# A change to a kernel

A Trainium2 kernel in raw Bass. Each change is traced through the code before it is run; then its result is given, and at the end why.

## The inputs

From the reference program:

~~~python
kernel_name = 'mk_cond_resid_d1_seqx_r4_d7d879'
_drawn_inputs = setup_inputs
def setup_inputs(seed: int=0):
    np.random.seed(seed)
    _w = jnp.asarray
    def _rec_inputs():
        import jax
        import jax.numpy as jnp
        _rk = jax.random.key(seed)
        x = -0.0005207 + 1.001 * jax.random.normal(jax.random.fold_in(_rk, 1), (16, 256, 256), jnp.float32)
        _lenS = 256 - jax.random.randint(jax.random.fold_in(_rk, 7), (16,), 0, max(1, 256 // 4) + 1, jnp.int32)
        _lenS2 = 256 - jax.random.randint(jax.random.fold_in(_rk, 8), (16,), 0, max(1, 256 // 4) + 1, jnp.int32)
        fside_Bx8_0 = jax.random.uniform(jax.random.fold_in(_rk, 11), (16, 8), jnp.float32, 0.0, 0.556406)
        condB_sharedgateprob = jax.random.uniform(jax.random.fold_in(_rk, 12), (16,), jnp.float32, 0.0, 0.794948)
        return (x, fside_Bx8_0, condB_sharedgateprob)
    x, fside_Bx8_0, condB_sharedgateprob = _rec_inputs()
    def _L0_cond_setup():
        import jax, jax.numpy as jnp
        import numpy as np
        E, B, S, D, F = (8, 2, 256, 256, 1024)
        key = jax.random.key(seed)
        ks = jax.random.split(key, 9)
        sc_d = 1.0 / np.sqrt(D)
        sc_f = 1.0 / np.sqrt(F)
        hidden_states = jax.random.normal(ks[0], (B, S, D), dtype=jnp.float32)
        gating_probs = jax.nn.softmax(jax.random.normal(ks[1], (B, E), dtype=jnp.float32), axis=-1)
        shared_gate_prob = jax.nn.sigmoid(jax.random.normal(ks[2], (B, 1), dtype=jnp.float32))
        Wg = jax.random.normal(ks[3], (E, D, F), dtype=jnp.float32) * sc_d
        Wu = jax.random.normal(ks[4], (E, D, F), dtype=jnp.float32) * sc_d
        Wd = jax.random.normal(ks[5], (E, F, D), dtype=jnp.float32) * sc_f
        Sg = jax.random.normal(ks[6], (D, F), dtype=jnp.float32) * sc_d
        Su = jax.random.normal(ks[7], (D, F), dtype=jnp.float32) * sc_d
        Sd = jax.random.normal(ks[8], (F, D), dtype=jnp.float32) * sc_f
        return {'hidden_states': hidden_states, 'gating_probs': gating_probs, 'shared_gate_prob': shared_gate_prob, 'Wg': Wg, 'Wu': Wu, 'Wd': Wd, 'Sg': Sg, 'Su': Su, 'Sd': Sd}
    _L0_cond_all = _L0_cond_setup()
    _L0_cond_in = {k: v for k, v in _L0_cond_all.items() if k in ('Wg', 'Wu', 'Wd', 'Sg', 'Su', 'Sd')}
    del _L0_cond_all
    return {'x': x, 'fside_Bx8_0': fside_Bx8_0, 'condB_sharedgateprob': condB_sharedgateprob, 'L0_cond_Wg': _L0_cond_in['Wg'], 'L0_cond_Wu': _L0_cond_in['Wu'], 'L0_cond_Wd': _L0_cond_in['Wd'], 'L0_cond_Sg': _L0_cond_in['Sg'], 'L0_cond_Su': _L0_cond_in['Su'], 'L0_cond_Sd': _L0_cond_in['Sd']}
def setup_inputs(seed=0):
    import zlib
    import numpy as np
    out = dict(_drawn_inputs(seed))
    spreads = {}
    factors = {}
    for name, (base, spread) in spreads.items():
        noise = np.random.default_rng([zlib.crc32(name.encode()), seed]).standard_normal(out[name].shape)
        drawn = base * np.exp(spread * noise) if base else spread * noise
        out[name] = jnp.asarray(drawn.astype(out[name].dtype))
    for name, factor in factors.items():
        out[name] = (out[name] * factor).astype(out[name].dtype)
    return out
~~~

## The kernel

This version passes the check below. Lines that stand in the diff are not repeated here, as marked.

~~~python
from contextlib import ExitStack
import concourse.bass as bass
from concourse import mybir
F32 = mybir.dt.float32
F32R = mybir.dt.float32r
ALU = mybir.AluOpType
# ... lines 7 to 324 stand in the diff
                nc.vector.tensor_copy(coef[:, ROUTED * BATCH :], shared_sb[:]).then_inc(coef_steps, 1)
                dve.wait_ge(coef_steps, 2)
# ... lines 327 to 373 stand in the diff
    from concourse.bass_utils import run_bass_kernel_spmd
    batch, seq, d = x.shape
    routed, _, f = L0_cond_Wg.shape
    tiles, dc, chunks = batch * seq // TOKENS, d // P, f // P
    xT = np.ascontiguousarray(np.asarray(x).reshape(tiles, TOKENS, dc, P).transpose(0, 3, 2, 1))
    def up(a):
        return a.reshape(-1, dc, P, chunks, P).transpose(0, 3, 2, 1, 4).reshape(-1, chunks, P, d)
    def down(a):
        return a.reshape(-1, chunks, P, d)
    w = np.concatenate(
        [
            np.concatenate([up(np.asarray(g)), up(np.asarray(u)), down(np.asarray(dn))], axis=3)
            for g, u, dn in ((L0_cond_Wg, L0_cond_Wu, L0_cond_Wd), (L0_cond_Sg, L0_cond_Su, L0_cond_Sd))
        ]
    )
    arrays = {
        "xT": xT,
        "w": np.ascontiguousarray(w),
        "probs": np.ascontiguousarray(fside_Bx8_0),
        "shared_gate": np.ascontiguousarray(condB_sharedgateprob),
    }
    nc = bacc.Bacc("TRN2", target_bir_lowering=False, num_devices=1)
    args = [nc.dram_tensor(n, a.shape, mybir.dt.from_np(a.dtype), kind="ExternalInput").ap() for n, a in arrays.items()]
    out = nc.dram_tensor("outT", xT.shape, F32, kind="ExternalOutput").ap()
    moe_kernel(nc, *args, out)
    r = run_bass_kernel_spmd(nc, [arrays], core_ids=[0])
    got = r.results[0]["outT"]
    return np.ascontiguousarray(got.transpose(0, 3, 2, 1)).reshape(batch, seq, d)
~~~

## The check

Each version is built for the chip and then run in the instruction-level simulator with its race detector on. The run must end, and the outputs must be finite and agree with the reference within bounds. A version can fail by a data race, a semaphore race, a deadlock, NaN or inf, wrong values, a read of memory that it has not written, or a refusal by the build. The simulator fills memory that was never written with NaN and refuses most reads of bytes that still belong to an earlier tile.

## Change 1, to the kernel above

~~~diff
--- before.py
+++ after.py
@@ -7,318 +7,407 @@
 ACT = mybir.ActivationFunctionType
 P = 128
 TOKENS = 512
-S_BUFS = 2
-H_BUFS = 4
+SLOTS = 4
+AHEAD = 2
+A11, A12, S3, A22, D0, D1, S1, S2, S4 = range(9)
+A21 = S3
+FORMS = 9
+RAW_FORMS = 6
+B11, T1, B21, T2, B22, T3, T4 = range(7)
+X_FORMS = 7
+X_AT = {0: (B11,), 1: (T1,), 2: (B21,), 3: (T2,), 4: (B22,), 5: (T3, T4)}
 def moe_kernel(nc, xT, w, probs, shared_gate, out):
     TILES, _, DC, _ = xT.shape
     EXPERTS, CHUNKS, _, W_COLS = w.shape
     BATCH, ROUTED = probs.shape
-    D = DC * P
     HALVES = BATCH // TILES
     SEQ = TOKENS // HALVES
-    assert EXPERTS == ROUTED + 1 and W_COLS == 3 * D and TILES % 2 == 0 and HALVES * TILES == BATCH
-    UNITS = TILES * CHUNKS
-    PAIRS = (TILES - 2) // 2
-    FREED = 2
-    LEAD = 3
-    GATE = slice(0, D)
-    REST = slice(D, 3 * D)
+    GROUPS = TILES // 2
+    PER = EXPERTS * CHUNKS
+    LAST = GROUPS * PER - 1
+    assert EXPERTS == ROUTED + 1 and W_COLS == RAW_FORMS * P and DC == 2 and TILES % 2 == 0
+    assert CHUNKS == 8 and HALVES * TILES == BATCH
     with ExitStack() as ctx:
         def sb(name, shape, dt=F32):
             return ctx.enter_context(nc.sbuf_tensor(name, shape, dt))
         def sem(name):
             return ctx.enter_context(nc.semaphore(name))
         acc = sb("acc", [P, TILES, DC, TOKENS])
-        x_hi = sb("x_hi", [P, TILES, DC, TOKENS], F32R)
-        x_lo = sb("x_lo", [P, TILES, DC, TOKENS], F32R)
-        w_raw = sb("w_raw", [P, CHUNKS, W_COLS])
-        w_hi = sb("w_hi", [P, CHUNKS, W_COLS], F32R)
-        w_lo = sb("w_lo", [P, CHUNKS, W_COLS], F32R)
-        silu = sb("silu", [P, S_BUFS, TOKENS])
-        h = sb("h", [P, S_BUFS, TOKENS])
-        h_hi = sb("h_hi", [P, H_BUFS, TOKENS], F32R)
-        h_lo = sb("h_lo", [P, H_BUFS, TOKENS], F32R)
+        x_sum = sb("x_sum", [P, 4, TOKENS])
+        x_hi = sb("x_hi", [P, 2, X_FORMS, TOKENS], F32R)
+        x_lo = sb("x_lo", [P, 2, X_FORMS, TOKENS], F32R)
+        w_raw = sb("w_raw", [P, SLOTS, FORMS * P])
+        w_hi = sb("w_hi", [P, SLOTS, FORMS * P], F32R)
+        w_lo = sb("w_lo", [P, SLOTS, FORMS * P], F32R)
+        tap_p1 = sb("tap_p1", [P, TOKENS])
+        tap_p5 = sb("tap_p5", [P, TOKENS])
+        tap_u2 = sb("tap_u2", [P, TOKENS])
+        gate = sb("gate", [P, 2, TOKENS])
+        up1 = sb("up1", [P, TOKENS])
+        silu = sb("silu", [P, 2, TOKENS])
+        h = sb("h", [P, 2, TOKENS])
+        h_hi = sb("h_hi", [P, 2, TOKENS], F32R)
+        h_lo = sb("h_lo", [P, 2, TOKENS], F32R)
         probs_sb = sb("probs_sb", [P, BATCH, ROUTED])
         shared_sb = sb("shared_sb", [P, BATCH])
         routed_part = sb("routed_part", [P, BATCH])
         coef = sb("coef", [P, EXPERTS * BATCH])
         warm = sb("warm", [P, 1])
-        gate_ps = ctx.enter_context(nc.psum_tensor("gate_ps", [P, 2, TOKENS], F32))
-        up_ps = ctx.enter_context(nc.psum_tensor("up_ps", [P, 2, TOKENS], F32))
+        chain_ps = ctx.enter_context(nc.psum_tensor("chain_ps", [P, 2, TOKENS], F32))
+        p2_ps = ctx.enter_context(nc.psum_tensor("p2_ps", [P, TOKENS], F32))
+        p53_ps = ctx.enter_context(nc.psum_tensor("p53_ps", [P, TOKENS], F32))
         down_ps = ctx.enter_context(nc.psum_tensor("down_ps", [P, 2, DC, TOKENS], F32))
-        w0_gate_loaded = sem("w0_gate_loaded")
-        x0_loaded = [sem(f"x0_loaded{c}") for c in range(DC)]
-        w_loaded = [sem(f"w_loaded{k}") for k in range(CHUNKS)]
-        x_loaded = [sem(f"x_loaded{t}") for t in range(1, TILES)]
+        x_loaded = [[sem(f"x_loaded{t}{c}") for c in range(DC)] for t in range(2)]
+        pair_loaded = [sem(f"pair{g}_loaded") for g in range(1, GROUPS)]
+        w_loaded = [sem(f"w_loaded{s}") for s in range(SLOTS)]
         gates_loaded = sem("gates_loaded")
         stored = sem("stored")
+        w_sums = sem("w_sums")
         w_hi_done = sem("w_hi_done")
-        w_split = sem("w_split")
-        w0_gate_hi_done = sem("w0_gate_hi_done")
-        w0_gate_split = sem("w0_gate_split")
-        x0_hi_done = [sem(f"x0_hi_done{c}") for c in range(DC)]
-        x0_split = sem("x0_split")
+        w_lo_done = sem("w_lo_done")
+        x_sums = sem("x_sums")
         x_hi_done = sem("x_hi_done")
-        x_split = sem("x_split")
-        gate_done = sem("gate_done")
-        up_done = sem("up_done")
-        down_done = sem("down_done")
-        silu_done = sem("silu_done")
-        prod_done = sem("prod_done")
-        h_hi_done = sem("h_hi_done")
-        h_split = sem("h_split")
-        tile_added = sem("tile_added")
-        last_sums = sem("last_sums")
-        last_added = sem("last_added")
+        x_lo_done = sem("x_lo_done")
+        p1_done = sem("p1_done")
+        p2_done = sem("p2_done")
+        p3_done = sem("p3_done")
+        p4_done = sem("p4_done")
+        p5_done = sem("p5_done")
+        p6_done = sem("p6_done")
+        p7_done = sem("p7_done")
+        down_done = [sem(f"down{t}_done") for t in range(2)]
+        p1_tapped = sem("p1_tapped")
+        p5_tapped = sem("p5_tapped")
+        u2_tapped = sem("u2_tapped")
+        silu_done = [sem(f"silu{t}_done") for t in range(2)]
+        h_hi_done = [sem(f"h{t}_hi_done") for t in range(2)]
+        gate0_done = sem("gate0_done")
+        gate1_done = sem("gate1_done")
+        up1_done = sem("up1_done")
+        h0_done = sem("h0_done")
+        h1_done = sem("h1_done")
+        h_lo_done = [sem(f"h{t}_lo_done") for t in range(2)]
+        added = [sem(f"added{t}") for t in range(2)]
         coef_steps = sem("coef_steps")
         warm_set = sem("warm_set")
         warmed = sem("warmed")
         block = ctx.enter_context(nc.Block())
+        def after(engine, signal, count):
+            if not isinstance(count, int) or count > 0:
+                engine.wait_ge(signal, count)
         @block.sync
         def _(sp):
             def load_weights(e, k):
-                sp.dma_start(w_raw[:, k, :], w[e, k]).then_inc(w_loaded[k], 16)
-            def load_tokens(t):
-                sp.dma_start(acc[:, t], xT[t]).then_inc(x_loaded[t - 1], 16)
-            sp.dma_start(acc[:, 0, 0, :], xT[0, :, 0, :]).then_inc(x0_loaded[0], 16)
-            sp.dma_start(w_raw[:, 0, GATE], w[0, 0, :, GATE]).then_inc(w0_gate_loaded, 16)
-            for c in range(1, DC):
-                sp.dma_start(acc[:, 0, c, :], xT[0, :, c, :]).then_inc(x0_loaded[c], 16)
-            sp.dma_start(w_raw[:, 0, REST], w[0, 0, :, REST]).then_inc(w_loaded[0], 16)
-            for k in range(1, CHUNKS):
+                sp.dma_start(w_raw[:, k % SLOTS, 0 : RAW_FORMS * P], w[e, k]).then_inc(w_loaded[k % SLOTS], 16)
+            def store(g):
+                for t in range(2):
+                    sp.wait_ge(added[t], g + 1)
+                    sp.dma_start(out[2 * g + t], acc[:, 2 * g + t]).then_inc(stored, 16)
+            def load_x(t, c):
+                sp.dma_start(acc[:, t, c, :], xT[t, :, c, :]).then_inc(x_loaded[t][c], 16)
+            load_x(0, 0)
+            load_weights(0, 0)
+            load_x(1, 0)
+            load_x(0, 1)
+            load_x(1, 1)
+            for k in range(1, SLOTS):
                 load_weights(0, k)
-            for t in range(1, TILES):
-                load_tokens(t)
-            with sp.Fori(1, EXPERTS) as e:
-                for k in range(CHUNKS):
-                    sp.wait_ge(w_split, (e - 1) * CHUNKS + k + 1)
-                    sp.dma_start(
-                        w_raw[:, k, :], w[bass.ds(e, 1), k, :, :].rearrange("a p c -> (a p) c")
-                    ).then_inc(w_loaded[k], 16)
-            with sp.Fori(0, TILES - 1) as t:
-                sp.wait_ge(tile_added, (EXPERTS - 1) * TILES + 1 + t)
-                sp.dma_start(
-                    out[bass.ds(t, 1)].rearrange("a p c n -> (a p) c n"),
-                    acc[:, bass.ds(t, 1)].rearrange("p a c n -> p (a c) n"),
-                ).then_inc(stored, 16)
-            for c in range(DC):
-                sp.wait_ge(last_added, c + 1)
-                sp.dma_start(out[TILES - 1, :, c, :], acc[:, TILES - 1, c, :]).then_inc(stored, 16)
-            sp.wait_ge(stored, 16 * (TILES - 1 + DC))
+            for t in range(2, TILES):
+                sp.dma_start(acc[:, t], xT[t]).then_inc(pair_loaded[t // 2 - 1], 16)
+            for g in range(GROUPS):
+                for k in range(SLOTS if g == 0 else 0, CHUNKS):
+                    sp.wait_ge(w_lo_done, g * PER + k - SLOTS + 1)
+                    load_weights(0, k)
+                if g > 0:
+                    store(g - 1)
+                with sp.Fori(1, EXPERTS) as e:
+                    for k in range(CHUNKS):
+                        sp.wait_ge(w_lo_done, g * PER + e * CHUNKS + k - SLOTS + 1)
+                        sp.dma_start(
+                            w_raw[:, k % SLOTS, 0 : RAW_FORMS * P],
+                            w[bass.ds(e, 1), k, :, :].rearrange("a p c -> (a p) c"),
+                        ).then_inc(w_loaded[k % SLOTS], 16)
+            store(GROUPS - 1)
+            sp.wait_ge(stored, 16 * TILES)
         @block.gpsimd
         def _(pool):
+            def cols(first, last):
+                return slice(first * P, (last + 1) * P)
+            def weight_sums(n, s):
+                raw = w_raw[:, s]
+                def step(dst, a, b, op):
+                    nc.gpsimd.tensor_tensor(raw[:, cols(dst, dst)], raw[:, cols(a, a)], raw[:, cols(b, b)], op).then_inc(
+                        w_sums, 1
+                    )
+                step(S1, A21, A22, ALU.add)
+                step(S3, A11, A21, ALU.subtract)
+                pool.wait_ge(w_sums, 4 * n + 1)
+                step(S2, S1, A11, ALU.subtract)
+                pool.wait_ge(w_sums, 4 * n + 3)
+                step(S4, A12, S2, ALU.subtract)
+            def weight_lo(n, s):
+                pool.wait_ge(w_hi_done, n + 1)
+                for part in range(3):
+                    c = cols(3 * part, 3 * part + 2)
+                    ins = nc.gpsimd.tensor_tensor(
+                        w_lo[:, s, c], w_raw[:, s, c], w_hi[:, s, c].bitcast(F32), ALU.subtract
+                    )
+                ins.then_inc(w_lo_done, 1)
+            def x_source(g, form):
+                t, c = {B11: (0, 0), B21: (0, 1), B22: (1, 1)}[form]
+                return acc[:, 2 * g + t, c, :]
+            def x_form(g, form):
+                x = [[acc[:, 2 * g + t, c, :] for t in range(2)] for c in range(DC)]
+                if form == T1:
+                    pool.wait_ge(x_lo_done, X_FORMS * g)
+                    nc.gpsimd.tensor_tensor(x_sum[:, 0], x[0][1], x[0][0], ALU.subtract).then_inc(x_sums, 1)
+                elif form == T2:
+                    pool.wait_ge(x_sums, 4 * g + 1)
+                    nc.gpsimd.tensor_tensor(x_sum[:, 1], x[1][1], x_sum[:, 0], ALU.subtract).then_inc(x_sums, 1)
+                elif form == T3:
+                    nc.gpsimd.tensor_tensor(x_sum[:, 2], x[1][1], x[0][1], ALU.subtract).then_inc(x_sums, 1)
+                elif form == T4:
+                    pool.wait_ge(x_sums, 4 * g + 2)
+                    nc.gpsimd.tensor_tensor(x_sum[:, 3], x[1][0], x_sum[:, 1], ALU.subtract).then_inc(x_sums, 1)
+            def x_form_lo(g, form):
+                src = {T1: 0, T2: 1, T3: 2, T4: 3}.get(form)
+                full = x_source(g, form) if src is None else x_sum[:, src]
+                pool.wait_ge(x_hi_done, X_FORMS * g + form + 1)
+                nc.gpsimd.tensor_tensor(
+                    x_lo[:, g % 2, form], full, x_hi[:, g % 2, form].bitcast(F32), ALU.subtract
+                ).then_inc(x_lo_done, 1)
+            def w_arrived(n, s, uses):
+                pool.wait_ge(w_loaded[s], 16 * uses)
             pool.dma_start(probs_sb[:], probs.partition_broadcast(P)).then_inc(gates_loaded, 16)
             pool.dma_start(shared_sb[:], shared_gate.partition_broadcast(P)).then_inc(gates_loaded, 16)
-            for t in range(1, TILES):
-                pool.wait_ge(x_loaded[t - 1], 16)
-                nc.gpsimd.tensor_copy(x_hi[:, t], acc[:, t]).then_inc(x_hi_done, 1)
-                pool.wait_ge(x_hi_done, t)
-                nc.gpsimd.tensor_tensor(
-                    x_lo[:, t], acc[:, t], x_hi[:, t].bitcast(F32), ALU.subtract
-                ).then_inc(x_split, 1)
+            w_arrived(0, 0, 1)
+            weight_sums(0, 0)
+            for g in range(GROUPS):
+                def steady(e, k, new_x=False):
+                    n = g * PER + e * CHUNKS + k
+                    s = (k + 1) % SLOTS
+                    if not isinstance(n, int) or n < LAST:
+                        w_arrived(n + 1, s, g * PER // SLOTS + e * (CHUNKS // SLOTS) + (k + 1) // SLOTS + 1)
+                        weight_sums(n + 1, s)
+                    if new_x:
+                        for form in X_AT.get(k, ()):
+                            x_form(g + 1, form)
+                    weight_lo(n, k % SLOTS)
+                    if new_x:
+                        for form in X_AT.get(k - AHEAD, ()):
+                            x_form_lo(g + 1, form)
+                if g + 1 < GROUPS:
+                    pool.wait_ge(pair_loaded[g], 32)
+                for k in range(CHUNKS):
+                    steady(0, k, new_x=g + 1 < GROUPS)
+                last_group = g == GROUPS - 1
+                with pool.Fori(1, EXPERTS - 1 if last_group else EXPERTS) as e:
+                    for k in range(CHUNKS):
+                        steady(e, k)
+                if last_group:
+                    for k in range(CHUNKS):
+                        steady(EXPERTS - 1, k)
         @block.tensor
         def _(pe):
-            def product(out_ps, k, cols, moving_hi, moving_lo, start, stop):
-                nc.tensor.matmul(out_ps, w_hi[:, k, cols], moving_hi, start=start, stop=False)
-                nc.tensor.matmul(out_ps, w_hi[:, k, cols], moving_lo, start=False, stop=False)
-                return nc.tensor.matmul(out_ps, w_lo[:, k, cols], moving_hi, start=False, stop=stop)
-            def tile_x(t):
-                if isinstance(t, int):
-                    return [(x_hi[:, t, c, :], x_lo[:, t, c, :]) for c in range(DC)]
-                return [
-                    tuple(x[:, bass.ds(t, 1), c, :].rearrange("p a n -> p (a n)") for x in (x_hi, x_lo))
-                    for c in range(DC)
-                ]
-            def first_gate():
-                g = gate_ps[:, 0, :]
+            def product(bank, s, form, hi, lo, start, stop, goes_on=False):
+                c = slice(form * P, (form + 1) * P)
+                on = dict(skip_group_check=goes_on)
+                nc.tensor.matmul(bank, w_hi[:, s, c], hi, start=start, stop=False, **on)
+                nc.tensor.matmul(bank, w_hi[:, s, c], lo, start=False, stop=False, **on)
+                return nc.tensor.matmul(bank, w_lo[:, s, c], hi, start=False, stop=stop, **on)
+            def down(g, k, t, start, stop):
                 for c in range(DC):
-                    cols = slice(c * P, (c + 1) * P)
-                    if c == 0:
-                        pe.wait_ge(w0_gate_hi_done, 1)
-                    pe.wait_ge(x0_hi_done[c], 1)
-                    nc.tensor.matmul(g, w_hi[:, 0, cols], x_hi[:, 0, c, :], start=(c == 0), stop=False)
-                    pe.wait_ge(x0_split, c + 1)
-                    nc.tensor.matmul(g, w_hi[:, 0, cols], x_lo[:, 0, c, :], start=False, stop=False)
-                pe.wait_ge(w0_gate_split, 1)
-                for c in range(DC):
-                    cols = slice(c * P, (c + 1) * P)
-                    last = nc.tensor.matmul(g, w_lo[:, 0, cols], x_hi[:, 0, c, :], start=False, stop=(c == DC - 1))
-                last.then_inc(gate_done, 1)
-            def gate_up(e, T, k, x, wait_banks=True, only_up=False):
-                pe.wait_ge(w_split, e * CHUNKS + k + 1)
-                sides = ((gate_ps, 0, gate_done, silu_done), (up_ps, D, up_done, prod_done))
-                for ps, column0, done, used in sides[1:] if only_up else sides:
-                    if wait_banks:
-                        pe.wait_ge(used, T * CHUNKS + k - 1)
-                    for c in range(DC):
-                        cols = slice(column0 + c * P, column0 + (c + 1) * P)
-                        last = product(ps[:, k % 2, :], k, cols, *x[c], start=(c == 0), stop=(c == DC - 1))
-                    last.then_inc(done, 1)
-            def down(T, k, parity, very_last=False):
-                pe.wait_ge(h_split, T * CHUNKS + k + 1)
-                for c in range(DC):
-                    cols = slice(2 * D + c * P, 2 * D + (c + 1) * P)
                     last = product(
-                        down_ps[:, parity, c, :], k, cols, h_hi[:, k % H_BUFS, :], h_lo[:, k % H_BUFS, :],
-                        start=(k == 0), stop=(k == CHUNKS - 1),
+                        down_ps[:, t, c, :], k % SLOTS, D0 + c, h_hi[:, t, :], h_lo[:, t, :], start, stop
                     )
-                    if very_last and c < DC - 1:
-                        last.then_inc(last_sums, 1)
-                last.then_inc(down_done, 1)
-            def tile(e, T, parity, x, following, wait_x=None, wait_added=True, next_expert=None):
+                last.then_inc(down_done[t], 1)
+            def unit(g, e, k, first=False):
+                n = g * PER + e * CHUNKS + k
+                s = k % SLOTS
+                chain = chain_ps[:, k % 2, :]
+                def x(form):
+                    if first:
+                        pe.wait_ge(x_lo_done, X_FORMS * g + form + 1)
+                    return x_hi[:, g % 2, form, :], x_lo[:, g % 2, form, :]
+                before = (g, k - 1) if k > 0 or not first else (g - 1, CHUNKS - 1)
+                opens = e == 0 and k == 1 if isinstance(e, int) else False
+                closes = first
+                pe.wait_ge(w_lo_done, n + 1)
+                after(pe, h0_done, n - 1)
+                product(chain, s, A11, *x(B11), start=True, stop=True).then_inc(p1_done, 1)
+                after(pe, gate1_done, n)
+                product(p53_ps[:], s, S1, *x(T1), start=True, stop=True).then_inc(p5_done, 1)
+                after(pe, gate0_done, n)
+                product(p2_ps[:], s, A12, *x(B21), start=True, stop=True).then_inc(p2_done, 1)
+                pe.wait_ge(p1_tapped, n + 1)
+                product(chain, s, S2, *x(T2), start=False, stop=True, goes_on=True).then_inc(p6_done, 1)
+                if not isinstance(n, int) or n > 0:
+                    pe.wait_ge(h_lo_done[1], n)
+                    if opens and g > 0:
+                        pe.wait_ge(added[1], g)
+                    down(before[0], (k - 1) % CHUNKS, 1, start=opens, stop=closes)
+                pe.wait_ge(p5_tapped, n + 1)
+                product(p53_ps[:], s, S4, *x(B22), start=False, stop=True, goes_on=True).then_inc(p3_done, 1)
+                pe.wait_ge(u2_tapped, n + 1)
+                product(chain, s, S3, *x(T3), start=False, stop=True, goes_on=True).then_inc(p7_done, 1)
+                if not isinstance(n, int) or n > 0:
+                    pe.wait_ge(h_lo_done[0], n)
+                    if opens and g > 0:
+                        pe.wait_ge(added[0], g)
+                    down(before[0], (k - 1) % CHUNKS, 0, start=opens, stop=closes)
+                pe.wait_ge(up1_done, n + 1)
+                product(chain, s, A22, *x(T4), start=False, stop=True, goes_on=True).then_inc(p4_done, 1)
+            for g in range(GROUPS):
                 for k in range(CHUNKS):
-                    down(T, k, parity)
-                    if k < CHUNKS - 2:
-                        gate_up(e, T, k + 2, x)
-                        continue
-                    if k == CHUNKS - 2 and wait_x is not None:
-                        pe.wait_ge(x_split, wait_x)
-                    if k == CHUNKS - 2 and wait_added:
-                        pe.wait_ge(tile_added, T)
-                    gate_up(e if next_expert is None else next_expert, T + 1, k + 2 - CHUNKS, following)
-            def last_tile(e, T, parity, x):
-                for k in range(CHUNKS):
-                    if k == CHUNKS - 3:
-                        gate_up(e, T, CHUNKS - 1, x)
-                    down(T, k, parity, very_last=(k == CHUNKS - 1))
-                    if k < CHUNKS - 3:
-                        gate_up(e, T, k + 2, x)
-            def pairs_of(e):
-                with pe.Fori(0, PAIRS) as q:
-                    t = 2 * q + 1
-                    T = e * TILES + t
-                    xs = [tile_x(t), tile_x(t + 1), tile_x(t + 2)]
-                    tile(e, T, 1, xs[0], xs[1], wait_x=t + 1)
-                    tile(e, T + 1, 0, xs[1], xs[2], wait_x=t + 2)
-            last_t = TILES - 1
-            first_gate()
-            gate_up(0, 0, 0, tile_x(0), wait_banks=False, only_up=True)
-            gate_up(0, 0, 1, tile_x(0), wait_banks=False)
-            tile(0, 0, 0, tile_x(0), tile_x(1), wait_x=1, wait_added=False)
-            with pe.Fori(0, EXPERTS - 1) as e:
-                pairs_of(e)
-                tile(e, e * TILES + last_t, 1, tile_x(last_t), tile_x(0), next_expert=e + 1)
-                tile(e + 1, (e + 1) * TILES, 0, tile_x(0), tile_x(1))
-            pairs_of(EXPERTS - 1)
-            last_tile(EXPERTS - 1, (EXPERTS - 1) * TILES + last_t, 1, tile_x(last_t))
+                    unit(g, 0, k, first=(k == 0))
+                with pe.Fori(1, EXPERTS) as e:
+                    for k in range(CHUNKS):
+                        unit(g, e, k)
+            for t in (1, 0):
+                pe.wait_ge(h_lo_done[t], LAST + 1)
+                down(GROUPS - 1, CHUNKS - 1, t, start=False, stop=True)
         @block.scalar
         def _(act):
-            def split_weights(e, k, down_unit=None):
-                act.wait_ge(w_loaded[k], (e + 1) * 16)
-                if down_unit is not None:
-                    act.wait_ge(down_done, down_unit + 1)
-                nc.scalar.copy(w_hi[:, k, :], w_raw[:, k, :]).then_inc(w_hi_done, 1)
-            def unit(T, k, first=False):
-                n = T * CHUNKS + k
-                act.wait_ge(gate_done, n + 1)
-                if not (first and k < S_BUFS):
-                    act.wait_ge(prod_done, n + 1 - S_BUFS)
-                nc.scalar.activation(silu[:, k % S_BUFS, :], gate_ps[:, k % 2, :], ACT.Silu).then_inc(silu_done, 1)
-                act.wait_ge(prod_done, n + 1)
-                if not (first and k < H_BUFS):
-                    act.wait_ge(down_done, n + 1 - H_BUFS)
-                nc.scalar.copy(h_hi[:, k % H_BUFS, :], h[:, k % S_BUFS, :]).then_inc(h_hi_done, 1)
-            def tile(T, first=False, splits=None):
-                for k in range(CHUNKS):
-                    unit(T, k, first)
-                    if splits is not None:
-                        splits(k)
-            def first_splits(k):
-                if k + LEAD < CHUNKS:
-                    split_weights(0, k + LEAD)
-            def late_splits(e, T_last):
-                def at(k):
-                    c = k + CHUNKS - FREED
-                    if c < CHUNKS:
-                        split_weights(e, c, T_last * CHUNKS + c)
-                return at
-            def early_splits(e, T_last):
-                def at(k):
-                    c = k - FREED
-                    if c >= 0:
-                        split_weights(e, c, T_last * CHUNKS + c)
-                return at
-            def pairs_of(e):
-                with act.Fori(0, PAIRS) as q:
-                    T = e * TILES + 2 * q + 1
-                    tile(T)
-                    tile(T + 1)
-            last_t = TILES - 1
+            def weight_hi(n, s):
+                act.wait_ge(w_sums, 4 * (n + 1))
+                after(act, down_done[0], n - SLOTS + 1)
+                nc.scalar.copy(w_hi[:, s, :], w_raw[:, s, :]).then_inc(w_hi_done, 1)
+            def x_form_hi(g, form):
+                src = {T1: 0, T2: 1, T3: 2, T4: 3}.get(form)
+                if src is None:
+                    t, c = {B11: (0, 0), B21: (0, 1), B22: (1, 1)}[form]
+                    full = acc[:, 2 * g + t, c, :]
+                    if g == 0:
+                        act.wait_ge(x_loaded[t][c], 16)
+                    else:
+                        act.wait_ge(pair_loaded[g - 1], 32)
+                else:
+                    full = x_sum[:, src]
+                    act.wait_ge(x_sums, 4 * g + src + 1)
+                after(act, p4_done, (g - 1) * PER)
+                nc.scalar.copy(x_hi[:, g % 2, form], full).then_inc(x_hi_done, 1)
+            def h_hi_of(t, n, done):
+                act.wait_ge(done, n + 1)
+                after(act, down_done[t], n)
+                nc.scalar.copy(h_hi[:, t], h[:, t]).then_inc(h_hi_done[t], 1)
+            def unit(g, e, k, new_x=False):
+                n = g * PER + e * CHUNKS + k
+                first = isinstance(n, int) and n == 0
+                act.wait_ge(p1_done, n + 1)
+                after(act, gate0_done, n)
+                nc.scalar.copy(tap_p1[:], chain_ps[:, k % 2, :]).then_inc(p1_tapped, 1)
+                act.wait_ge(p5_done, n + 1)
+                after(act, up1_done, n)
+                nc.scalar.copy(tap_p5[:], p53_ps[:]).then_inc(p5_tapped, 1)
+                if not first:
+                    h_hi_of(0, n - 1, h0_done)
+                act.wait_ge(p6_done, n + 1)
+                after(act, gate1_done, n)
+                nc.scalar.copy(tap_u2[:], chain_ps[:, k % 2, :]).then_inc(u2_tapped, 1)
+                act.wait_ge(gate0_done, n + 1)
+                after(act, h0_done, n)
+                nc.scalar.activation(silu[:, 0], gate[:, 0], ACT.Silu).then_inc(silu_done[0], 1)
+                if not isinstance(n, int) or n + AHEAD <= LAST:
+                    weight_hi(n + AHEAD, (k + AHEAD) % SLOTS)
+                if new_x:
+                    for form in X_AT.get(k, ()):
+                        x_form_hi(g + 1, form)
+                act.wait_ge(gate1_done, n + 1)
+                after(act, h1_done, n)
+                nc.scalar.activation(silu[:, 1], gate[:, 1], ACT.Silu).then_inc(silu_done[1], 1)
+                h_hi_of(1, n, h1_done)
             act.wait_ge(warm_set, 1)
             nc.scalar.activation(warm[:], warm[:], ACT.Silu).then_inc(warmed, 1)
-            act.wait_ge(w0_gate_loaded, 16)
-            nc.scalar.copy(w_hi[:, 0, GATE], w_raw[:, 0, GATE]).then_inc(w0_gate_hi_done, 1)
-            for c in range(1, DC):
-                act.wait_ge(x0_loaded[c], 16)
-                nc.scalar.copy(x_hi[:, 0, c, :], acc[:, 0, c, :]).then_inc(x0_hi_done[c], 1)
-            act.wait_ge(w_loaded[0], 16)
-            nc.scalar.copy(w_hi[:, 0, REST], w_raw[:, 0, REST]).then_inc(w_hi_done, 1)
-            for k in range(1, LEAD):
-                split_weights(0, k)
-            tile(0, first=True, splits=first_splits)
-            with act.Fori(0, EXPERTS - 1) as e:
-                pairs_of(e)
-                T_last = e * TILES + last_t
-                tile(T_last, splits=early_splits(e + 1, T_last))
-                tile(T_last + 1, splits=late_splits(e + 1, T_last))
-            pairs_of(EXPERTS - 1)
-            tile((EXPERTS - 1) * TILES + last_t)
+            x_form_hi(0, B11)
+            weight_hi(0, 0)
+            for form in range(1, X_FORMS):
+                x_form_hi(0, form)
+            weight_hi(1, 1)
+            for g in range(GROUPS):
+                for k in range(CHUNKS):
+                    unit(g, 0, k, new_x=g + 1 < GROUPS)
+                last_group = g == GROUPS - 1
+                with act.Fori(1, EXPERTS - 1 if last_group else EXPERTS) as e:
+                    for k in range(CHUNKS):
+                        unit(g, e, k)
+                if last_group:
+                    for k in range(CHUNKS):
+                        unit(g, EXPERTS - 1, k)
+            h_hi_of(0, LAST, h0_done)
         @block.vector
         def _(dve):
-            def split_weights(e, k):
-                dve.wait_ge(w_hi_done, e * CHUNKS + k + 1)
-                nc.vector.tensor_tensor(
-                    w_lo[:, k, :], w_raw[:, k, :], w_hi[:, k, :].bitcast(F32), ALU.subtract
-                ).then_inc(w_split, 1)
-            def add_tile(T, t, parity, half):
-                if half == 0:
-                    dve.wait_ge(down_done, (T + 1) * CHUNKS)
-                s = slice(half * SEQ, (half + 1) * SEQ)
-                if isinstance(t, int):
-                    a = acc[:, t, :, s]
+            def coef_of(g, e, t, half):
+                c = e * BATCH + (2 * g + t) * HALVES + half
+                return coef[:, c : c + 1] if isinstance(c, int) else coef[:, bass.ds(c, 1)]
+            def half_of(half):
+                return slice(half * SEQ, (half + 1) * SEQ)
+            def h0(g, e, k, n):
+                dve.wait_ge(p4_done, n + 1)
+                dve.wait_ge(silu_done[0], n + 1)
+                after(dve, h_hi_done[0], n)
+                after(dve, h_lo_done[0], n)
+                for half in range(HALVES):
+                    s = half_of(half)
+                    ins = nc.vector.scalar_tensor_tensor(
+                        h[:, 0, s], silu[:, 0, s], coef_of(g, e, 0, half), chain_ps[:, k % 2, s], ALU.mult, ALU.mult
+                    )
+                ins.then_inc(h0_done, 1)
+            def h1(g, e, n):
+                dve.wait_ge(silu_done[1], n + 1)
+                dve.wait_ge(up1_done, n + 1)
+                after(dve, h_lo_done[1], n)
+                for half in range(HALVES):
+                    s = half_of(half)
+                    ins = nc.vector.scalar_tensor_tensor(
+                        h[:, 1, s], silu[:, 1, s], coef_of(g, e, 1, half), up1[:, s], ALU.mult, ALU.mult
+                    )
+                ins.then_inc(h1_done, 1)
+            def h_lo_of(t, n):
+                dve.wait_ge(h_hi_done[t], n + 1)
+                after(dve, down_done[t], n)
+                nc.vector.tensor_tensor(h_lo[:, t], h[:, t], h_hi[:, t].bitcast(F32), ALU.subtract).then_inc(
+                    h_lo_done[t], 1
+                )
+            def gate0(n):
+                dve.wait_ge(p2_done, n + 1)
+                dve.wait_ge(p1_tapped, n + 1)
+                after(dve, silu_done[0], n)
+                nc.vector.tensor_tensor(gate[:, 0], tap_p1[:], p2_ps[:], ALU.add).then_inc(gate0_done, 1)
+            def gate1(n):
+                dve.wait_ge(p3_done, n + 1)
+                dve.wait_ge(u2_tapped, n + 1)
+                after(dve, silu_done[1], n)
+                nc.vector.tensor_tensor(gate[:, 1], tap_u2[:], p53_ps[:], ALU.add).then_inc(gate1_done, 1)
+            def up_of_1(n, k):
+                dve.wait_ge(p7_done, n + 1)
+                dve.wait_ge(p5_tapped, n + 1)
+                after(dve, h1_done, n)
+                nc.vector.tensor_tensor(up1[:], tap_p5[:], chain_ps[:, k % 2, :], ALU.add).then_inc(up1_done, 1)
+            def add(g, t, n):
+                dve.wait_ge(down_done[t], n + 1)
+                a = acc[:, 2 * g + t]
+                nc.vector.tensor_tensor(a, down_ps[:, t], a, ALU.add).then_inc(added[t], 1)
+            def unit(g, e, k):
+                n = g * PER + e * CHUNKS + k
+                if isinstance(e, int) and e == 0 and k == 0:
+                    before = (g - 1, EXPERTS - 1, CHUNKS - 1)
+                elif k == 0:
+                    before = (g, e - 1, CHUNKS - 1)
                 else:
-                    a = acc[:, bass.ds(t, 1), :, s].rearrange("p a c n -> p (a c) n")
-                c = T * HALVES + half
-                c = coef[:, c : c + 1] if isinstance(c, int) else coef[:, bass.ds(c, 1)]
-                ins = nc.vector.scalar_tensor_tensor(a, down_ps[:, parity, :, s], c, a, ALU.mult, ALU.add)
-                if half == HALVES - 1:
-                    ins.then_inc(tile_added, 1)
-            def unit(T, k, first=False, between=None):
-                n = T * CHUNKS + k
-                dve.wait_ge(up_done, n + 1)
-                dve.wait_ge(silu_done, n + 1)
-                if not (first and k < S_BUFS):
-                    dve.wait_ge(h_split, n + 1 - S_BUFS)
-                nc.vector.tensor_tensor(
-                    h[:, k % S_BUFS, :], silu[:, k % S_BUFS, :], up_ps[:, k % 2, :], ALU.mult
-                ).then_inc(prod_done, 1)
-                if between is not None:
-                    between()
-                dve.wait_ge(h_hi_done, n + 1)
-                nc.vector.tensor_tensor(
-                    h_lo[:, k % H_BUFS, :], h[:, k % S_BUFS, :], h_hi[:, k % H_BUFS, :].bitcast(F32), ALU.subtract
-                ).then_inc(h_split, 1)
-            def tile(T, parity, previous=None, first=False, splits=None):
-                for k in range(CHUNKS):
-                    between = None
-                    if previous is not None and 1 <= k <= HALVES:
-                        def between(half=k - 1):
-                            add_tile(T - 1, previous, 1 - parity, half)
-                    unit(T, k, first, between)
-                    if splits is not None:
-                        splits(k)
-            def first_splits(k):
-                if k + LEAD < CHUNKS:
-                    split_weights(0, k + LEAD)
-            def late_splits(e):
-                return lambda k: split_weights(e, k + CHUNKS - FREED) if k < FREED else None
-            def early_splits(e):
-                return lambda k: split_weights(e, k - FREED) if k >= FREED else None
-            def pairs_of(e):
-                with dve.Fori(0, PAIRS) as q:
-                    T = e * TILES + 2 * q + 1
-                    tile(T, 1, previous=2 * q)
-                    tile(T + 1, 0, previous=2 * q + 1)
+                    before = (g, e, k - 1)
+                closes = before[0] != g
+                if before[0] >= 0:
+                    h0(*before, n - 1)
+                    h_lo_of(1, n - 1)
+                gate0(n)
+                if before[0] >= 0:
+                    h_lo_of(0, n - 1)
+                gate1(n)
+                up_of_1(n, k)
+                h1(g, e, n)
+                if closes and before[0] >= 0:
+                    for t in (1, 0):
+                        add(before[0], t, n - 1)
             def coefficients():
                 dve.wait_ge(gates_loaded, 32)
                 nc.vector.tensor_scalar(routed_part[:], shared_sb[:], -1.0, 1.0, ALU.mult, ALU.add).then_inc(coef_steps, 1)
@@ -327,47 +416,44 @@
                 for e in range(ROUTED):
                     nc.vector.tensor_tensor(coef[:, e * BATCH : (e + 1) * BATCH], probs_sb[:, :, e], routed_part[:], ALU.mult).then_inc(coef_steps, 1)
                 dve.wait_ge(coef_steps, 2 + ROUTED)
-            last_t = TILES - 1
+            def first_x():
+                x = [[acc[:, t, c, :] for t in range(2)] for c in range(DC)]
+                def lo(form, full):
+                    dve.wait_ge(x_hi_done, form + 1)
+                    nc.vector.tensor_tensor(
+                        x_lo[:, 0, form], full, x_hi[:, 0, form].bitcast(F32), ALU.subtract
+                    ).then_inc(x_lo_done, 1)
+                dve.wait_ge(x_loaded[0][0], 16)
+                dve.wait_ge(x_loaded[1][0], 16)
+                nc.vector.tensor_tensor(x_sum[:, 0], x[0][1], x[0][0], ALU.subtract).then_inc(x_sums, 1)
+                lo(B11, x[0][0])
+                dve.wait_ge(x_loaded[0][1], 16)
+                dve.wait_ge(x_loaded[1][1], 16)
+                dve.wait_ge(x_sums, 1)
+                nc.vector.tensor_tensor(x_sum[:, 1], x[1][1], x_sum[:, 0], ALU.subtract).then_inc(x_sums, 1)
+                lo(T1, x_sum[:, 0])
+                nc.vector.tensor_tensor(x_sum[:, 2], x[1][1], x[0][1], ALU.subtract).then_inc(x_sums, 1)
+                lo(B21, x[1][0])
+                dve.wait_ge(x_sums, 2)
+                nc.vector.tensor_tensor(x_sum[:, 3], x[1][0], x_sum[:, 1], ALU.subtract).then_inc(x_sums, 1)
+                lo(T2, x_sum[:, 1])
+                lo(B22, x[1][1])
+                lo(T3, x_sum[:, 2])
+                lo(T4, x_sum[:, 3])
             nc.vector.memset(warm[:], 0.0).then_inc(warm_set, 1)
-            dve.wait_ge(x0_loaded[0], 16)
-            nc.vector.tensor_copy(x_hi[:, 0, 0, :], acc[:, 0, 0, :]).then_inc(x0_hi_done[0], 1)
-            for c in range(DC):
-                dve.wait_ge(x0_hi_done[c], 1)
-                nc.vector.tensor_tensor(
-                    x_lo[:, 0, c, :], acc[:, 0, c, :], x_hi[:, 0, c, :].bitcast(F32), ALU.subtract
-                ).then_inc(x0_split, 1)
-            dve.wait_ge(w0_gate_hi_done, 1)
-            nc.vector.tensor_tensor(
-                w_lo[:, 0, GATE], w_raw[:, 0, GATE], w_hi[:, 0, GATE].bitcast(F32), ALU.subtract
-            ).then_inc(w0_gate_split, 1)
-            dve.wait_ge(w_hi_done, 1)
-            nc.vector.tensor_tensor(
-                w_lo[:, 0, REST], w_raw[:, 0, REST], w_hi[:, 0, REST].bitcast(F32), ALU.subtract
-            ).then_inc(w_split, 1)
-            for k in range(1, LEAD):
-                split_weights(0, k)
-            tile(0, 0, first=True, splits=first_splits)
+            first_x()
             coefficients()
-            with dve.Fori(0, EXPERTS - 1) as e:
-                pairs_of(e)
-                T_last = e * TILES + last_t
-                tile(T_last, 1, previous=last_t - 1, splits=early_splits(e + 1))
-                tile(T_last + 1, 0, previous=last_t, splits=late_splits(e + 1))
-            pairs_of(EXPERTS - 1)
-            T_last = (EXPERTS - 1) * TILES + last_t
-            tile(T_last, 1, previous=last_t - 1)
-            for c in range(DC):
-                if c < DC - 1:
-                    dve.wait_ge(last_sums, c + 1)
-                else:
-                    dve.wait_ge(down_done, (T_last + 1) * CHUNKS)
-                for half in range(HALVES):
-                    s = slice(half * SEQ, (half + 1) * SEQ)
-                    a, at = acc[:, last_t, c, s], T_last * HALVES + half
-                    ins = nc.vector.scalar_tensor_tensor(
-                        a, down_ps[:, 1, c, s], coef[:, at : at + 1], a, ALU.mult, ALU.add
-                    )
-                ins.then_inc(last_added, 1)
+            for g in range(GROUPS):
+                for k in range(CHUNKS):
+                    unit(g, 0, k)
+                with dve.Fori(1, EXPERTS) as e:
+                    for k in range(CHUNKS):
+                        unit(g, e, k)
+            h0(GROUPS - 1, EXPERTS - 1, CHUNKS - 1, LAST)
+            h_lo_of(1, LAST)
+            h_lo_of(0, LAST)
+            for t in (1, 0):
+                add(GROUPS - 1, t, LAST)
 def kernel(x, fside_Bx8_0, condB_sharedgateprob, L0_cond_Wg, L0_cond_Wu, L0_cond_Wd, L0_cond_Sg, L0_cond_Su, L0_cond_Sd):
     import numpy as np
     import concourse.bacc as bacc
~~~

### Trace

1. The diff, in order.
   - Constants: `SLOTS`, `AHEAD`, nine weight forms, seven x forms, `X_AT`.
   - SBUF: new `x_sum`, `tap_*`, `gate`, `up1`; resized `x_hi/x_lo`, `w_*`, `silu`, `h*`.
   - PSUM: `chain_ps` (2 banks), `p2_ps`, `p53_ps`, `down_ps` (4).
   - Semaphores: replaced by per-product and per-tap ones.
   - SP: four weight slots, pair loads, two stores per group.
   - Pool: `weight_sums`, `weight_lo`, x sums and x low parts.
   - PE: seven products per unit, downs one unit late.
   - ACT: taps, silu, high parts. DVE: gates, up, h, low parts, `first_x`, `add`.

2. Sizes. TILES = 8, GROUPS = 4, PER = 72, LAST = 287, HALVES = 2. SBUF bytes per partition: acc 32768, x_sum 8192, x_hi and x_lo 57344, the three w buffers 55296, taps 6144, gate 4096, up1 2048, silu 4096, h 4096, h_hi and h_lo 8192, under 2 KiB for the rest. That is about 184 KB, well inside. PSUM is 2+1+1+4 = 8 banks, exactly full.

3. Does the algebra give gate and up? Rows of A are gate and up, columns are c; B is `x[c][t]`. S1 = A21+A22, S2 = S1-A11, S3 = A11-A21, S4 = A12-S2. T1 = B12-B11, T2 = B22-T1, T3 = B22-B12, and `x[1][0], x_sum[:, 1], ALU.subtract` gives T4 = B21-T2. The chain is P1, +P6 (U2), +P7 (U3), +P4. With that sign of T4 the chain ends as up of tile 0. gate0 = P1+P2, gate1 = U2+P5+P3, up1 = U3+P5. All four match Winograd's form. The coefficient moves from the final add into h, with `e * BATCH + (2*g+t)*HALVES + half`, so batches 0 and 1 fall on tile 0. The values agree.

4. Accumulation flags. `product(chain, s, S2, ..., start=False, ... goes_on=True)` continues a bank whose P1 had start. The Trainium skill's PSUM page says a start matmul clears the bits of its own bank only; intervening products and downs use other banks, so the chain's bits stay set. Each `down_ps[:, t, c]` is one bank, opened at e = 0, k = 1 (unit 0's down) and closed at the next group's k = 0. For group 3 the tail closes it.

5. Bank hazards. P1 of n rewrites bank k%2, used by n-2: `after(pe, h0_done, n - 1)` covers h0 of n-2, the last reader. P6 waits `p1_tapped`, P7 `u2_tapped`, P4 `up1_done`; P3 waits `p5_tapped`. The next P5 waits `gate1_done` n, and P2 waits `gate0_done` n. The opening downs wait `added[t]` g. Every reader of a bank is fenced from PE, and ACT's and DVE's reads of a bank are separated by a PE write between them.

6. Weight slots. Loading n=4 waits w_lo_done 1; group 1, k=0 (n=72) waits 69, meaning unit 68, the same slot. ACT's `weight_hi(n)` waits down_done[0] ≥ n-3, so unit n-4 has made its last use: PE issues down for t=1, then t=0, after that unit's products. `w_lo` follows `w_hi_done`. Arrival count at e=8, k=7: 18g+16+2+1 = 18(g+1)+1, the next group's first. Columns 6 to 8 are never loaded, but all three are written by sums before `w_sums` reaches 4(n+1), on which ACT waits.

7. Does S3 overwrite A21 too early? `step(S1, A21, A22)` is followed at once by `step(S3, A11, A21)`, with `A21 = S3`, and no wait between. It is a write after a read on Pool. The Trainium skill's GPSIMD page warns of partitions that a different core wrote; here each core touches the same 16 partitions in both instructions and finishes its share of S1 first. S3 itself is an exact in-place overlap, read before write element by element. The read-after-write pairs do have waits: S2 on 4n+1, S4 on 4n+3. That overwrite is left to the queue, with no semaphore.

8. x forms. Increment order on `x_hi_done`, `x_lo_done` is form order 0..6 in both `first_x` and `X_AT`. The first seven low increments come from DVE, later ones from Pool; can they mix? Pool's T1 at k=1 waits `x_lo_done` 7g before any Pool increment (first low at k=2), so no. The same wait fences `x_sum` reuse: every ACT reader precedes the low part. Buffer g%2: group 2 waits p4_done 72, group 0's products being over. Forms at k=5 get their low parts at k=7, so none is left over.

9. SBUF buffers between units. tap_p1 waits gate0_done n, tap_p5 up1_done n, tap_u2 gate1_done n; gate[t] waits silu_done[t] n; silu[t] waits h0/h1_done n; h, h_hi and h_lo wait h_lo_done or down_done of the preceding unit. DVE's own read of up1 waits `up1_done` n+1. No missing fence appears.

10. Deadlock, middle unit n. PE P1, P5, P2 need only unit n-1's gates and h0 of n-2. ACT taps P1, P5, then h_hi(0,n-1) needs h0(n-1), first on DVE and needing P4(n-1). DVE's h_lo(1,n-1) needs ACT's last step of n-1. gate0(n) needs P2. P6 feeds tap_u2; down1 needs h_lo(1,n-1), ready. P3 then P7 precede down0, so gate1 and up1 can complete. silu1 stands behind weight_hi(n+2), which needs Pool's steady(n+1), which needs w_hi(n) from ACT unit n-2 and load n+2, freed by w_lo of n-2. No cycle.

11. Ends. n=0 skips the downs and zero counts; ACT's weight_hi(1) needs 8 sums, which steady(0) gives before its weight_lo(0). SP's store(g-1) waits for adds made in unit (g,0,0), after all e=0 loads of g are issued, so it cannot starve that unit. Last: PE drains t=1 then t=0, ACT makes h_hi(0,287), DVE adds, SP stores and waits 128. In loops, `before` at k=0 has e-1, giving coef column 16(e-1)+..., right for the preceding unit.

12. Operand legality: Pool touches SBUF only; each DVE instruction has at most one PSUM input; the wide add reads two banks, as the Vector engine may. Rounding grows by a few additions on hi/lo-split operands, small against an fp32 comparison.

13. Weighing: no certain fault was found. The riskiest access is the S3 overwrite, left to Pool's order within each core at `step(S3, A11, A21, ALU.subtract)`; a smaller risk is the tolerance. The forecast is a pass.

Verdict before the run: it passes the check (chance of passing: 80 in 100).

### Result

The version passed the check.

## Why change 1 passed

A near version failed with a semaphore race:

~~~text
SemaphoreRace: Pool (I-441) waits for semaphore $104 more_x_loaded >= 32, which can be met by SP (I-60) (incremented it to 16), SP (I-61) (incremented it to 32) and also by SP (I-64) (incremented it to 80), SP (I-65) (incremented it to 96): on hardware the wait may pass after either.
~~~

From that version to this one (the hunks that bear on the fault; 11 others are left out):

~~~diff
--- before.py
+++ after.py
@@ -58,5 +59,5 @@
         down_ps = ctx.enter_context(nc.psum_tensor("down_ps", [P, 2, DC, TOKENS], F32))
         x_loaded = [[sem(f"x_loaded{t}{c}") for c in range(DC)] for t in range(2)]
-        more_x_loaded = sem("more_x_loaded")
+        pair_loaded = [sem(f"pair{g}_loaded") for g in range(1, GROUPS)]
         w_loaded = [sem(f"w_loaded{s}") for s in range(SLOTS)]
         gates_loaded = sem("gates_loaded")
@@ -113,5 +114,5 @@
                 load_weights(0, k)
             for t in range(2, TILES):
-                sp.dma_start(acc[:, t], xT[t]).then_inc(more_x_loaded, 16)
+                sp.dma_start(acc[:, t], xT[t]).then_inc(pair_loaded[t // 2 - 1], 16)
             for g in range(GROUPS):
                 for k in range(SLOTS if g == 0 else 0, CHUNKS):
@@ -192,13 +190,15 @@
                         w_arrived(n + 1, s, g * PER // SLOTS + e * (CHUNKS // SLOTS) + (k + 1) // SLOTS + 1)
                         weight_sums(n + 1, s)
-                    if form is not None:
-                        x_form(g + 1, form)
+                    if new_x:
+                        for form in X_AT.get(k, ()):
+                            x_form(g + 1, form)
                     weight_lo(n, k % SLOTS)
-                    if form is not None:
-                        x_form_lo(g + 1, form)
+                    if new_x:
+                        for form in X_AT.get(k - AHEAD, ()):
+                            x_form_lo(g + 1, form)
                 if g + 1 < GROUPS:
-                    pool.wait_ge(more_x_loaded, 16 * 2 * (g + 1))
+                    pool.wait_ge(pair_loaded[g], 32)
                 for k in range(CHUNKS):
-                    steady(0, k, form=k if k < X_FORMS and g + 1 < GROUPS else None)
+                    steady(0, k, new_x=g + 1 < GROUPS)
                 last_group = g == GROUPS - 1
                 with pool.Fori(1, EXPERTS - 1 if last_group else EXPERTS) as e:
@@ -280,5 +281,5 @@
                         act.wait_ge(x_loaded[t][c], 16)
                     else:
-                        act.wait_ge(more_x_loaded, 16 * 2 * g)
+                        act.wait_ge(pair_loaded[g - 1], 32)
                 else:
                     full = x_sum[:, src]
~~~

The loads of tiles 2 to 7 are where this version could most easily have broken. SP issues six transfers back to back with no wait between them, and Pool and ACT need them one pair at a time.

The near version put all six on `more_x_loaded`, 16 each and 96 in total. Pool waited there with `pool.wait_ge(more_x_loaded, 16 * 2 * (g + 1))`, which is 32 for the first pair. The message states the rule: I-60 and I-61 can meet that wait, and so can I-64 and I-65, so it does not show which tiles landed. The Trainium skill's DMA page agrees: engines finish independently, nothing orders the transfers across engines, and two in flight on one semaphore can fill each other's count.

Here `.then_inc(pair_loaded[t // 2 - 1], 16)` gives tiles 2-3, 4-5 and 6-7 a semaphore each. Two transfers still share one, but `pool.wait_ge(pair_loaded[g], 32)` and ACT's `act.wait_ge(pair_loaded[g - 1], 32)` ask for everything that semaphore ever receives, 2 × 16, so only both arrivals can meet them.

The two versions also differ in the `X_AT` schedule and in the 11 hunks left out. What each of those does alone is not run.

The trace in hindsight. The pass was forecast, but no step decided the riskiest point. Step 1 names "pair loads", yet no later step checks `pair_loaded` or asks which transfers can meet a wait of 32. Step 8 closes the order of `x_lo_done` and the reuse of `x_sum`, not the arrival of `acc`.

Two details of the trace are false, though neither changes its verdict. Step 1 lists `silu` and all of `h*` as resized, but `S_BUFS` was 2, so `silu` and `h` keep the shape [P, 2, TOKENS]; only `h_hi` and `h_lo` shrink, from 4 buffers to 2. Step 10 says that P1, P5 and P2 need only the gates and `h0`, but `pe.wait_ge(w_lo_done, n + 1)` stands before P1; that low part needs `w_hi` of n, which ACT makes in unit n-2, so it closes no cycle. The SBUF total is 183492 bytes, the arrival count at e = 8, k = 7 is 18g + 19, and the stores sum to 8 × 16 = 128.

Step 13's doubt about tolerance is settled for the check's inputs. The overwrite of `A21` by `S3` in step 7 passed the race detector; on a chip it is not run.

To carry over. When several DMA loads are in flight on one semaphore, list every increment that could meet each wait; a wait identifies particular loads only if every increment it does not count is ordered after the wait or after the increments it counts.
